# A change to a kernel

A Trainium2 kernel in raw Bass. Each change is traced through the code before it is run; then its result is given, and at the end why.

## The inputs

From the reference program:

~~~python
kernel_name = 'mk_cond_resid_d4_seqx_r2_4a7519'
~~~

The reference program's inputs, by name, type and shape:

~~~text
x: float32 [16, 512, 512]
cond_1024: float32 [16, 512]
itok_BxS_2_50255: int32 [16, 512]
L0_cond_conv_b: float32 [512]
L0_cond_Wp: float32 [512, 128]
L0_cond_bp: float32 [128]
L0_cond_Ws: float32 [512, 64]
L0_cond_bs: float32 [64]
L0_cond_A_log: float32 [64]
L0_cond_dt_log: float32 [64]
L0_cond_Wo: float32 [64, 512]
L0_cond_bo: float32 [512]
L1_cond_Wx: float32 [512, 2048]
L1_cond_Wh: float32 [512, 2048]
L1_cond_b: float32 [2048]
L2_cond_time_maa_k: float32 [512]
L2_cond_time_maa_r: float32 [512]
L2_cond_w_recept: float32 [512, 512]
L2_cond_w_key: float32 [16, 512, 1024]
L2_cond_w_value: float32 [16, 1024, 512]
~~~

## The kernel

This version passes the check below. Parts that the changes do not touch are left out, as marked.

~~~python
from contextlib import ExitStack
import concourse.bass as bass
from concourse import mybir
F32 = mybir.dt.float32
I32 = mybir.dt.int32
F32R = mybir.dt.float32r
ALU = mybir.AluOpType
ACT = mybir.ActivationFunctionType
AX = mybir.AxisListType
P = 128
B, T, D = 16, 512, 512
KD = D // P
H = 512
N_STATE = 64
TAPS = 16
NTOK = B * T
STEPS = 8
TILE = STEPS * B
NTILE = T // STEPS
HALO = (TAPS - 1) * B
WIN = HALO + TILE
E = 16
FF = 1024
KF = FF // P
CAP = max(4, NTOK // E)
GCOLS = 4 * P
MIX = 512
# ... lines 28 to 33 stand in the diff
        self.nc, self.top, self.last, self.made = nc, 0, 0, 0
        self.base = -(-nc.sbuf_base // 32) * 32
        ctx.enter_context(nc.sbuf_tensor("slab", [P, self.SLAB // 4], F32))
    def __call__(self, *shape, dt=F32, at=None):
# ... lines 38 to 40 left out
        self.last = self.top if at is None else at
        if at is None:
            self.top += -(-size // 32) * 32
        assert self.top <= self.SLAB, self.top
        self.made += 1
        return self.nc.alloc_sbuf_tensor_at(f"buf{self.made}", [P, *shape], dt, offset=self.base + self.last)[:]
def build(nc, ins, out):
    x2_d = nc.dram_tensor("x2_scratch", (KD, P, NTOK), F32, kind="Internal").ap()
    xw_d = nc.dram_tensor("input_gates_scratch", (2, KD, TILE, GCOLS), F32, kind="Internal").ap()
    r_d = nc.dram_tensor("gate_scratch", (KD, P, NTOK), F32, kind="Internal").ap()
    slot_d = nc.dram_tensor("slot_scratch", (NTOK,), I32, kind="Internal").ap()
    rows_d = nc.dram_tensor("expert_in_scratch", (E * CAP, D), F32, kind="Internal").ap()
    y_d = nc.dram_tensor("expert_out_scratch", (E * CAP + 1, D), F32, kind="Internal").ap()
    with ExitStack() as ctx:
        carve = Carver(nc, ctx)
        banks = [ctx.enter_context(nc.psum_tensor(f"bank{i}", [P, 512], F32)) for i in range(8)]
        ident = carve(P)
        cond = carve(KD, B)
# ... lines 59 to 77 stand in the diff
    expert_no = carve(E, SEG)
    slot_base = carve(E, SEG)
    onehot = carve(E, SEG)
    segment = carve(E, SEG)
    count = carve(E, SEG)
    before = carve(P)
    offset = carve(E)
    slot_f = carve(SEG)
    slot_i = carve(SEG).bitcast(I32)
    psum_off = banks[0]
# ... lines 88 to 107 stand in the diff
            src = slot_d.rearrange("(b c t) -> t b c", b=B, t=STEPS)
# ... lines 109 to 119 stand in the diff
            nc.gpsimd.iota(expert_no, pattern=[[1, E], [0, SEG]], base=0, channel_multiplier=0,
                           allow_small_or_imprecise_dtypes=True).then_inc(consts, 1)
            nc.gpsimd.iota(slot_base, pattern=[[CAP, E], [0, SEG]], base=-1 - E * CAP, channel_multiplier=0,
                           allow_small_or_imprecise_dtypes=True).then_inc(consts, 1)
            pool.wait_ge(consts, 5)
            nc.gpsimd.affine_select(out=ident, in_=ident, compare_op=ALU.not_equal, fill=1.0, base=0,
                                    pattern=[[-1, P]], channel_multiplier=1).then_inc(consts, 1)
            nc.gpsimd.affine_select(out=before, in_=before, compare_op=ALU.is_ge, fill=1.0, base=0,
                                    pattern=[[-1, P]], channel_multiplier=1).then_inc(consts, 1)
            nc.gpsimd.memset(segment[:, :, 0:1], 0.0).then_inc(consts, 1)
        @block.tensor
        def _(pe):
            pe.wait_ge(consts, 8)
            pe.wait_ge(steps, 6)
            nc.tensor.matmul(psum_off[:, 0:E], before, count[:, :, SEG - 1], start=True,
                             stop=True).then_inc(offsets_made, 1)
        @block.vector
        def _(dve):
            v = nc.vector
            dve.wait_ge(ids_landed, 16)
            v.tensor_scalar(hashed, ids, E - 1, None, ALU.bitwise_and).then_inc(steps, 1)
            dve.wait_ge(steps, 1)
            v.tensor_scalar(ids, hashed, float(HASH), None, ALU.mult).then_inc(steps, 1)
            dve.wait_ge(steps, 2)
            v.tensor_scalar(hashed, ids, E - 1, None, ALU.bitwise_and).then_inc(steps, 1)
            dve.wait_ge(steps, 3)
            v.tensor_copy(expert, hashed).then_inc(steps, 1)
            dve.wait_ge(steps, 4)
            dve.wait_ge(consts, 8)
            v.tensor_tensor(onehot, expert.unsqueeze(1).broadcast_to([P, E, SEG]), expert_no,
                            ALU.is_equal).then_inc(steps, 1)
            dve.wait_ge(steps, 5)
            v.tensor_tensor_scan(count.rearrange("p e i -> p (e i)"), segment.rearrange("p e i -> p (e i)"),
                                 onehot.rearrange("p e i -> p (e i)"), 0.0, ALU.mult, ALU.add).then_inc(steps, 1)
            dve.wait_ge(offsets_made, 1)
            v.tensor_copy(offset, psum_off[:, 0:E]).then_inc(steps, 1)
            dve.wait_ge(steps, 7)
            v.tensor_tensor(count, count, offset.unsqueeze(2).broadcast_to([P, E, SEG]),
                            ALU.add).then_inc(steps, 1)
            dve.wait_ge(steps, 8)
            v.scalar_tensor_tensor(out=onehot, in0=count, scalar=float(CAP), in1=onehot, op0=ALU.is_le,
                                   op1=ALU.mult).then_inc(steps, 1)
            v.tensor_tensor(count, count, slot_base, ALU.add).then_inc(steps, 1)
            dve.wait_ge(steps, 10)
            v.tensor_tensor(count, count, onehot, ALU.mult).then_inc(steps, 1)
            dve.wait_ge(steps, 11)
# ... lines 166 to 179 stand in the diff
    center = [carve(KD, TILE) for _ in range(2)]
    conv = [carve(KD, TILE) for _ in range(2)]
# ... lines 182 to 192 stand in the diff
    pre_ifg, pre_o = carve(3 * P), carve(P)
    sig_if, sig_o = carve(2, P), carve(P)
    gcand, cell, term_f, term_i, tanh_cT = [carve(P) for _ in range(5)]
    c_gate, z_abs, z_exp, z_ln, z_relu, drive_b = [carve(TILE)[0:N_STATE] for _ in range(6)]
    y = carve(TILE)[0:N_STATE + 1]
    drive = carve(B, STEPS)[0:N_STATE]
    state = carve(B, STEPS)[0:N_STATE]
# ... lines 200 to 206 stand in the diff
             "pre_g_ready", "pre_o_ready", "if_ready", "g_ready", "o_ready", "terms_ready", "c_ready",
             "tc_ready", "xw_summed", "xw_ready", "soft_abs", "sp_passed", "pool_passed"]
    s = {n: ctx.enter_context(nc.semaphore("rc_" + n)) for n in names}
    window_landed, center_landed, laid_landed, x2_stored, xw_stored = (
        [ctx.enter_context(nc.semaphore(f"rc_{n}{i}")) for i in range(2)]
# ... lines 212 to 222 stand in the diff
    PROJECT_AT, INPUTS_AT, SOFT_AT, SCAN_AT, OUTPUTS_AT = 0, 1, 0, 6, 7
    def tiles(eng, body):
        for n in range(2):
            body(n, 0, n, 3)
# ... lines 227 to 233 left out
    with nc.Block() as block:
        @block.sync
        def _(sp):
# ... lines 237 to 241 left out
            def load_window(m, par):
                if later(m, 2):
                    sp.wait_ge(s["conv_done"], KD * TAPS * (m - 1))
                sp.dma_start(window[par], x_dram[:, :, bass.ds(m * TILE - HALO, WIN)])\
                    .then_inc(window_landed[par], 16)
            def lay_out(m, par):
                def out(q):
                    sp.wait_ge(s["xw_ready"], KD * m + q + 1)
                    sp.dma_start(xw_d[par, q], xw[:, q, :]).then_inc(xw_stored[q % 2], 16)
                def back(q):
                    sp.wait_ge(xw_stored[q % 2], 32 * m + 16 * (q // 2) + 16)
                    sp.dma_start(laid[par][32 * q:32 * q + B, :, :],
                                 xw_d[par, q].rearrange("(t b) n -> b t n", b=B)).then_inc(laid_landed[par], 16)
                out(0)
                for q in range(1, KD):
                    out(q)
# ... lines 258 to 273 stand in the diff
            load_center(2, 0)
            def tile(n, pair, par, ahead):
                if ahead == 3:
                    load_center(n + 3, 1 - par)
# ... lines 278 to 281 left out
                sp.dma_start(x2_d.rearrange("c p n -> p c n")[:, :, bass.ds(n * TILE, TILE)], x2[par])\
# ... lines 283 to 288 left out
        @block.gpsimd
        def _(pool):
            g = nc.gpsimd
            g.memset(window[0][:, :, 0:HALO], 0.0).then_inc(s["bufs_zeroed"], 1)
            g.memset(window[1][:, :, 0:HALO - TILE], 0.0).then_inc(s["bufs_zeroed"], 1)
            g.memset(cell, 0.0).then_inc(s["bufs_zeroed"], 1)
            g.memset(state, 0.0).then_inc(s["bufs_zeroed"], 1)
            for par in range(2):
                g.memset(laid[par], 0.0).then_inc(s["bufs_zeroed"], 1)
# ... lines 298 to 305 stand in the diff
            def split_low(n, par):
                pool.wait_ge(s["x1_hi_ready"], n + 1)
                if later(n, 2):
# ... lines 309 to 314 stand in the diff
                if later(n, 2):
                    pool.wait_ge(x2_stored[par], 16 * pair)
                for st in range(STEPS):
                    pool.wait_ge(s["hT_ready"], STEPS * n + st + 2)
                    cols = slice(st * B, (st + 1) * B)
                    g.tensor_tensor(x2[par][:, :, cols], x1[par][:, :, cols], hT[(st + 1) % 2][:, :, 0:B], ALU.add)\
                        .then_inc(s["hT_free"], 1)
# ... lines 322 to 327 stand in the diff
            def project(n, par):
                pe.wait_ge(s["conv_done"], KD * TAPS * (n + 1))
                if later(n, 1):
                    pe.wait_ge(s["drive_ready"], n)
                for k in range(KD):
                    last = mm(proj_ps, wp[:, k, :], conv[par][:, k, :], start=k == 0, stop=k == KD - 1)
                last.then_inc(s["proj_done"], 1)
            def inputs(n, par):
                pe.wait_ge(center_landed[par], 16 * (n // 2 + 1) if isinstance(n, int) else 8 * (n - par) + 16)
                pe.wait_ge(s["soft_abs"], n + 1)
                for k in range(KD):
                    last = mm(u_ps, ws[:, k, :], center[par][:, k, :], start=k == 0,
                              stop=k == KD - 1)
                last.then_inc(s["u_done"], 1)
            def outputs(n, par):
                pe.wait_ge(s["y_ready"], n + 1)
                for m in range(KD):
                    last = mm(out_ps[:, m * P:(m + 1) * P], wo[:, m * P:(m + 1) * P], y, start=True, stop=True)
                last.then_inc(s["out_done"], 1)
            def input_products(n, par, start, count):
                for i in range(start, start + count):
                    q, k, part = i // (KD * 3), i // 3 % KD, i % 3
                    cols = slice(q * GCOLS, (q + 1) * GCOLS)
                    if i == 0:
                        pe.wait_ge(s["x1_split"], n + 1)
                    if k == 0 and part == 0 and (later(n, 1) or q >= 2):
                        pe.wait_ge(s["xw_ready"], KD * n + q - 1)
                    last = mm(xw_ps[q % 2][:, :], (x1_lo if part == 2 else x1_hi)[par][:, k, :],
                              (wx_lo if part == 1 else wx_hi)[:, k, cols], start=k == 0 and part == 0,
# ... lines 357 to 371 stand in the diff
                    pe.wait_ge(s["hT_ready"], STEPS * n + st + 1)
                    for bank, c0, c1, done_sem in ((ifg_ps, 0, 3 * P, "ifg_done"), (o_gate_ps, 3 * P, 4 * P, "o_done")):
                        for k in range(KD):
                            for j in range(KD):
                                last = mm(bank[32 * j:32 * j + 32, 0:c1 - c0], hT[st % 2][:, k, :],
                                          wh[:, k, j * GCOLS + c0:j * GCOLS + c1], start=k == 0, stop=k == KD - 1,
                                          skip_group_check=True)
                        last.then_inc(s[done_sem], 1)
# ... lines 380 to 382 left out
                    input_products(n + 1, 1 - par, done, first)
                    pe.wait_ge(s["c_ready"], STEPS * n + st + 1)
                    nc.tensor.transpose(cell_turned[:, 0:P], cell, ident).then_inc(s["c_turned"], 1)
                    input_products(n + 1, 1 - par, done + first, second)
                    pe.wait_ge(s["o_ready"], STEPS * n + st + 1)
                    nc.tensor.transpose(o_turned[:, 0:P], sig_o, ident).then_inc(s["o_turned"], 1)
                    input_products(n + 1, 1 - par, done + first + second, share - first - second)
# ... lines 390 to 397 left out
        @block.scalar
        def _(act):
            a = nc.scalar.activation
            def soft_first(n):
# ... lines 402 to 404 left out
                a(c_gate, proj_ps[N_STATE:2 * N_STATE, :], ACT.Tanh, bias=bp_c).then_inc(s["gate_c_ready"], 1)
                a(z_relu, proj_ps[0:N_STATE, :], ACT.Relu, bias=bp_b)
                a(z_abs, proj_ps[0:N_STATE, :], ACT.Abs, bias=bp_b).then_inc(s["soft_abs"], 1)
# ... lines 408 to 411 left out
                a(z_ln, z_exp, ACT.Ln, bias=1.0).then_inc(s["soft_ready"], 1)
            def split_high(n, par):
                act.wait_ge(s["x1_ready"], n + 1)
# ... lines 415 to 421 stand in the diff
            for i in range(2):
                a(scratch[:, i:i + 1], scratch[:, i:i + 1], ACT.Exp, scale=-1.0).then_inc(s["soft_exp"], 1)
# ... lines 424 to 430 stand in the diff
                soft_first(n)
                soft_last(n)
                split_high(n, n)
# ... lines 434 to 452 left out
        @block.vector
        def _(dve):
            v = nc.vector
            def convolve(n, pair, par, lots):
                if 0 in lots:
                    dve.wait_ge(window_landed[par], 16 * (pair + 1))
                    if later(n, 2):
                        dve.wait_ge(s["proj_done"], n - 1)
                for i in lots:
                    for k in range(KD):
                        src = window[par][:, k, i * B:i * B + TILE]
                        if i == 0:
                            v.tensor_scalar(conv[par][:, k, :], src, taps[:, k, 0:1], conv_b[:, k:k + 1], ALU.mult,
                                            ALU.add).then_inc(s["conv_done"], 1)
                        else:
                            dve.wait_ge(s["conv_done"], KD * TAPS * n + KD * (i - 1) + k + 1)
                            v.scalar_tensor_tensor(out=conv[par][:, k, :], in0=src, scalar=taps[:, k, i:i + 1],
                                                   in1=conv[par][:, k, :], op0=ALU.mult,
                                                   op1=ALU.add).then_inc(s["conv_done"], 1)
            def scan(n):
# ... lines 473 to 476 left out
                v.scalar_tensor_tensor(out=drive.rearrange("p b t -> p t b"),
                                       in0=u_ps.rearrange("p (t b) -> p t b", b=B),
                                       scalar=bs, in1=drive_b.rearrange("p (t b) -> p t b", b=B), op0=ALU.add,
                                       op1=ALU.mult).then_inc(s["drive_ready"], 1)
                dve.wait_ge(s["drive_ready"], n + 1)
                v.scalar_tensor_tensor(out=drive[:, :, 0], in0=state[:, :, STEPS - 1], scalar=decay,
# ... lines 483 to 489 left out
                v.scalar_tensor_tensor(out=y[0:N_STATE].rearrange("p (t b) -> p t b", b=B),
                                       in0=state.rearrange("p b t -> p t b"), scalar=delta,
# ... lines 492 to 497 left out
                v.tensor_tensor(x1[par].rearrange("p k n -> p (k n)"), out_ps[:, :],
                                center[par].rearrange("p k n -> p (k n)"), ALU.add).then_inc(s["x1_ready"], 1)
            def keep_inputs(n, q):
# ... lines 501 to 507 stand in the diff
            v.scalar_tensor_tensor(out=scratch[:, 2:3], in0=a_log, scalar=0.0, in1=scratch[:, 1:2], op0=ALU.max,
                                   op1=ALU.add).then_inc(s["small_ready"], 1)
            dve.wait_ge(s["small_ready"], 6)
            v.tensor_tensor(scratch[:, 3:4], delta, scratch[:, 2:3], ALU.mult).then_inc(s["small_ready"], 1)
            dve.wait_ge(s["small_ready"], 7)
            v.tensor_scalar(decay, scratch[:, 3:4], -1.0, 1.0, ALU.mult, ALU.add).then_inc(s["small_ready"], 1)
            dve.wait_ge(s["small_ready"], 8)
            nc.vector.memset(y[N_STATE:], 1.0).then_inc(s["y_ones"], 1)
            dve.wait_ge(s["bufs_zeroed"], 8)
            flat = decays.rearrange("p b t -> p (b t)")
            v.tensor_scalar(flat, flat, decay, None, ALU.mult).then_inc(s["small_ready"], 1)
            dve.wait_ge(s["small_ready"], 9)
            convolve(0, 0, 0, range(TAPS))
            for k in range(KD):
                dve.wait_ge(s["wx_hi_ready"], k + 1)
                v.tensor_tensor(wx_lo[:, k, :], wx_raw[:, k, :], wx_hi[:, k, :].bitcast(F32), ALU.subtract)\
# ... lines 524 to 534 stand in the diff
                for st in range(STEPS):
                    t1 = STEPS * n + st + 1
                    dve.wait_ge(s["ifg_done"], t1)
                    v.tensor_tensor(pre_ifg[:, 0:2 * P], ifg_ps[:, 0:2 * P], laid[par][:, st, 0:2 * P], ALU.add)\
# ... lines 539 to 555 left out
                    if ahead >= 1 and st in KEEP_AT:
                        keep_inputs(n + 1, KEEP_AT[st])
# ... lines 558 to 561 left out
                    if ahead >= 3:
                        convolve(n + 3, pair + 1 + par, 1 - par, (2 * st, 2 * st + 1))
            tiles(dve, tile)
def mix_phase(nc, ctx, ins, carve, banks, keep, x2_d, r_d, rows_d):
    ident, cond, slot = keep["ident"], keep["cond"], keep["slot"]
    wr = carve(KD, D)
# ... lines 568 to 573 left out
    rows = [carve(SUB, D) for _ in range(2)]
    index = [[carve(1).bitcast(I32) for _ in range(SUB)] for _ in range(2)]
    r_ps, t_ps = banks[0:4], banks[4:8]
    names = ["weights_landed", "halo_ready", "shift_ready", "xk_ready", "xr_ready", "r_summed", "gate_ready",
             "rows_turned", "rows_ready", "index_ready", "passed"]
    s = {n: ctx.enter_context(nc.semaphore("mx_" + n)) for n in names}
    landed, gate_stored, scattered = ([ctx.enter_context(nc.semaphore(f"mx_{n}{i}")) for i in range(2)]
# ... lines 581 to 587 left out
    x2v, rv = x2_d.rearrange("c p n -> p c n"), r_d.rearrange("c p n -> p c n")
    with nc.Block() as block:
        @block.sync
        def _(sp):
            sp.dma_start(wr, ins["wr"]).then_inc(s["weights_landed"], 16)
            sp.dma_start(maa_k, ins["maa_k"]).then_inc(s["weights_landed"], 16)
            sp.dma_start(maa_r, ins["maa_r"]).then_inc(s["weights_landed"], 16)
            def tile(n, pair, par, first):
                if not first:
                    sp.wait_ge(s["xr_ready"], KD * (n - 1))
                if first and par == 0:
                    sp.dma_start(win[0][:, :, B:], x2v[:, :, 0:MIX]).then_inc(landed[0], 16)
                else:
                    sp.dma_start(win[par], x2v[:, :, bass.ds(n * MIX - B, B + MIX)]).then_inc(landed[par], 16)
            tiles(sp, tile)
            for par in range(2):
                sp.wait_ge(landed[par], 16 * NMIX // 2)
        @block.gpsimd
        def _(pool):
            nc.gpsimd.tensor_copy(win[0][:, :, 0:B], cond).then_inc(s["halo_ready"], 1)
            def tile(n, pair, par, first):
                if not first:
                    pool.wait_ge(scattered[par], 16 * SUB * pair)
                    pool.sem_inc(s["passed"], 1)
                for u in range(SUB):
                    nc.gpsimd.tensor_copy(index[par][u], slot[:, bass.ds(n * SUB + u, 1)])\
                        .then_inc(s["index_ready"], 1)
                pool.wait_ge(s["index_ready"], SUB * n + SUB)
                for u in range(SUB):
                    pool.wait_ge(s["rows_ready"], SUB * n + u + 1)
                    pool.sem_inc(s["passed"], 1)
                    nc.gpsimd.indirect_dma_start(
                        out=rows_d, out_offset=bass.IndirectOffsetOnAxis(ap=index[par][u], axis=0),
                        in_=rows[par][:, u, :], in_offset=None, bounds_check=E * CAP - 1,
                        oob_is_err=False).then_inc(scattered[par], 16)
            tiles(pool, tile)
            for par in range(2):
                pool.wait_ge(scattered[par], 16 * SUB * (NMIX // 2))
        @block.tensor
        def _(pe):
            pe.wait_ge(s["weights_landed"], 48)
            def tile(n, pair, par, first):
                for u in range(SUB):
# ... lines 631 to 633 left out
                    for k in range(KD):
                        last = nc.tensor.transpose(t_ps[u][:, k * P:(k + 1) * P], xk[par][:, k, u * P:(u + 1) * P],
                                                   ident)
                    last.then_inc(s["rows_turned"], 1)
                pe.wait_ge(s["xr_ready"], KD * (n + 1))
                for m in range(KD):
                    if not (first and par == 0):
                        pe.wait_ge(s["gate_ready"], KD * n + m - KD + 1)
                    for k in range(KD):
                        last = nc.tensor.matmul(r_ps[m][:, :], wr[:, k, m * P:(m + 1) * P], xr[par][:, k, :],
                                                start=k == 0, stop=k == KD - 1)
                    last.then_inc(s["r_summed"], 1)
            tiles(pe, tile)
        @block.scalar
        def _(act):
            def tile(n, pair, par, first):
                if not first:
                    act.wait_ge(scattered[par], 16 * SUB * pair)
                for u in range(SUB):
                    act.wait_ge(s["rows_turned"], SUB * n + u + 1)
                    nc.scalar.activation(rows[par][:, u, :], t_ps[u][:, :], ACT.Copy).then_inc(s["rows_ready"], 1)
                if not first:
                    act.wait_ge(gate_stored[par], 16 * pair)
                for m in range(KD):
                    act.wait_ge(s["r_summed"], KD * n + m + 1)
                    nc.scalar.activation(gate[par][:, m, :], r_ps[m][:, :], ACT.Sigmoid).then_inc(s["gate_ready"], 1)
                act.wait_ge(s["gate_ready"], KD * n + KD)
                act.dma_start(rv[:, :, bass.ds(n * MIX, MIX)], gate[par]).then_inc(gate_stored[par], 16)
            tiles(act, tile)
            for par in range(2):
                act.wait_ge(gate_stored[par], 16 * NMIX // 2)
        @block.vector
        def _(dve):
            v = nc.vector
            dve.wait_ge(s["weights_landed"], 48)
            dve.wait_ge(s["halo_ready"], 1)
            def tile(n, pair, par, first):
                dve.wait_ge(landed[par], 16 * (pair + 1))
                v.tensor_tensor(shift[par], win[par][:, :, 0:MIX], win[par][:, :, B:], ALU.subtract)\
                    .then_inc(s["shift_ready"], 1)
                dve.wait_ge(s["shift_ready"], n + 1)
                for dst, maa, done, used, per in ((xk, maa_k, "xk_ready", "rows_turned", SUB),
                                                  (xr, maa_r, "xr_ready", "r_summed", KD)):
                    if not first:
                        dve.wait_ge(s[used], per * (n - 1))
                    for k in range(KD):
                        v.scalar_tensor_tensor(out=dst[par][:, k, :], in0=shift[par][:, k, :],
                                               scalar=maa[:, k:k + 1], in1=win[par][:, k, B:], op0=ALU.mult,
                                               op1=ALU.add).then_inc(s[done], 1)
            tiles(dve, tile)
def split_products(nc, out, left, right, first, last):
    nc.tensor.matmul(out, left[0], right[0], start=first, stop=False)
    nc.tensor.matmul(out, left[0], right[1], start=False, stop=False)
    return nc.tensor.matmul(out, left[1], right[0], start=False, stop=last)
def expert_phase(nc, ctx, ins, carve, banks, keep, rows_d, y_d):
    ident = keep["ident"]
    NS = CAP // P
    wk_raw, wv_raw = carve(KD, FF), carve(KF, D)
    wk_hi, wk_lo = carve(KD, FF, dt=F32R), carve(KD, FF, dt=F32R)
    wv_hi, wv_lo = carve(KF, D, dt=F32R), carve(KF, D, dt=F32R)
    rows = [carve(NS, D) for _ in range(2)]
    xT_hi, xT_lo = ([carve(KD, CAP, dt=F32R) for _ in range(2)] for _ in range(2))
    relu = [carve(CAP) for _ in range(2)]
    square = [carve(CAP) for _ in range(2)]
    hid_hi, hid_lo = carve(KF, CAP, dt=F32R), carve(KF, CAP, dt=F32R)
    y = [carve(D) for _ in range(2)]
    t_ps, h_ps, y_ps = banks[0:2], banks[2:6], banks[6:8]
# ... lines 701 to 703 left out
    s = {n: ctx.enter_context(nc.semaphore("ex_" + n)) for n in names}
    landed, stored = ([ctx.enter_context(nc.semaphore(f"ex_{n}{i}")) for i in range(2)]
                      for n in ("rows_landed", "y_stored"))
    def experts(eng, body):
        for e in range(2):
            body(e, e)
        with eng.Fori(1, E // 2 - 1) as pair:
            for par in range(2):
                body(2 * pair + par, par)
        for e in range(E - 2, E):
# ... lines 714 to 716 left out
    def is_last(e):
        return isinstance(e, int) and e == E - 1
    with nc.Block() as block:
        @block.sync
        def _(sp):
            def load_rows(e, par):
                if later(e, 2):
                    sp.wait_ge(s["turned"], KD * (e - 1))
                src = rows_d[bass.ds(e * CAP, CAP), :].rearrange("(a p) d -> p a d", p=P)
                sp.dma_start(rows[par], src).then_inc(landed[par], 16)
            load_rows(0, 0)
            def one(e, par):
                if later(e, 1):
                    sp.wait_ge(s["wk_ready"], KD * e)
                sp.dma_start(wk_raw, ins["wk"][:, bass.ds(e * KD, KD), :]).then_inc(s["wk_landed"], 16)
                if not is_last(e):
                    load_rows(e + 1, 1 - par)
                if later(e, 1):
                    sp.wait_ge(s["wv_ready"], KF * e)
                sp.dma_start(wv_raw, ins["wv"][:, bass.ds(e * KF, KF), :]).then_inc(s["wv_landed"], 16)
            experts(sp, one)
        @block.gpsimd
        def _(pool):
            def one(e, par):
                for a in range(NS):
                    pool.wait_ge(s["y_ready"], NS * e + a + 1)
                    pool.dma_start(y_d[bass.ds(e * CAP + a * P, P), :], y[a % 2]).then_inc(stored[a % 2], 16)
            experts(pool, one)
            for par in range(2):
                pool.wait_ge(stored[par], 16 * E * NS // 2)
        @block.tensor
        def _(pe):
            def turn(e, par):
                pe.wait_ge(landed[par], 16 * (e // 2 + 1) if isinstance(e, int) else 8 * (e - par) + 16)
                for k in range(KD):
                    if later(e, 1) or k >= 2:
                        pe.wait_ge(s["xT_ready"], KD * e + k - 1)
                    for a in range(NS):
                        last = nc.tensor.transpose(t_ps[k % 2][:, a * P:(a + 1) * P],
                                                   rows[par][:, a, k * P:(k + 1) * P], ident)
                    last.then_inc(s["turned"], 1)
            turn(0, 0)
            def one(e, par):
                pe.wait_ge(s["wk_ready"], KD * (e + 1))
                pe.wait_ge(s["xT_ready"], KD * (e + 1))
                for f in range(KF):
# ... lines 763 to 765 left out
                    for k in range(KD):
                        last = split_products(nc, h_ps[f % 4][:, :], (wk_hi[:, k, cols], wk_lo[:, k, cols]),
                                              (xT_hi[par][:, k, :], xT_lo[par][:, k, :]), k == 0, k == KD - 1)
                    last.then_inc(s["h_summed"], 1)
# ... lines 770 to 773 left out
                for a in range(NS):
# ... lines 775 to 777 left out
                    for f in range(KF):
                        last = split_products(nc, y_ps[a % 2][:, :], (hid_hi[:, f, cols], hid_lo[:, f, cols]),
                                              (wv_hi[:, f, :], wv_lo[:, f, :]), f == 0, f == KF - 1)
                    last.then_inc(s["y_summed"], 1)
            experts(pe, one)
        @block.scalar
# ... lines 784 to 815 left out
        @block.vector
# ... lines 817 to 848 left out
def mask_phase(nc, ctx, ins, carve, banks, keep, x2_d, r_d, y_d, out):
    ident, cond, slot = keep["ident"], keep["cond"], keep["slot"]
# ... lines 851 to 853 left out
    rows = [carve(D) for _ in range(4)]
# ... lines 855 to 865 left out
    t_ps = banks[0:2]
    names = ["index_ready", "passed", "turned", "gated_ready", "x3_ready", "places_made", "abs_ready", "inv_ready", "pi_ready",
             "half_ready", "rv_ready", "limit_ready", "cum_ready", "chosen_ready", "level_ready", "masked_ready", "final_ready"]
    s = {n: ctx.enter_context(nc.semaphore("mk_" + n)) for n in names}
    gathered = [ctx.enter_context(nc.semaphore(f"mk_gathered{i}")) for i in range(4)]
    landed, stored = ([ctx.enter_context(nc.semaphore(f"mk_{n}{i}")) for i in range(2)] for n in ("landed", "stored"))
# ... lines 872 to 879 left out
    def units(eng, body):
# ... lines 881 to 885 left out
        for par in range(2):
            body(NU - 2 + par, par, NU // 2 - 1, "last")
    x3_flat = x3.rearrange("p c b t -> p (c b t)")
    x2v, rv_d = x2_d.rearrange("c p n -> p c n"), r_d.rearrange("c p n -> p c n")
# ... lines 890 to 892 left out
    with nc.Block() as block:
        @block.sync
        def _(sp):
            def tile(n, quad, i, first):
                if not (first and i < 2):
                    sp.wait_ge(s["x3_ready"], n - 1)
                sp.dma_start(x2[i % 2], x2v[:, :, bass.ds(n * P, P)]).then_inc(landed[i % 2], 16)
                sp.dma_start(gate[i % 2], rv_d[:, :, bass.ds(n * P, P)]).then_inc(landed[i % 2], 16)
            tiles(sp, tile)
            def unit(u, par, pair, kind):
                sp.wait_ge(s["final_ready"], u + 1)
                sp.dma_start(out[:, bass.ds(u * T, T)], final[par]).then_inc(stored[par], 16)
            units(sp, unit)
            for par in range(2):
                sp.wait_ge(stored[par], 16 * NU // 2)
        @block.gpsimd
        def _(pool):
            g = nc.gpsimd
            g.iota(places, pattern=[[1, T + 1]], base=0, channel_multiplier=0,
# ... lines 912 to 915 left out
            def tile(n, quad, i, first):
# ... lines 917 to 922 left out
                g.indirect_dma_start(out=rows[i], out_offset=None, in_=y_d,
# ... lines 924 to 933 left out
        @block.tensor
        def _(pe):
            def tile(n, quad, i, first):
                pe.wait_ge(gathered[i], 16 * (quad + 1))
                if not (first and i < 2):
                    pe.wait_ge(s["gated_ready"], n - 1)
                for k in range(KD):
                    last = nc.tensor.transpose(t_ps[i % 2][:, k * P:(k + 1) * P], rows[i][:, k * P:(k + 1) * P], ident)
                last.then_inc(s["turned"], 1)
            tiles(pe, tile)
        @block.scalar
        def _(act):
            act.wait_ge(s["places_made"], 4)
            act.wait_ge(s["x3_ready"], NTILE)
            def absolute(u, par, kind):
                if kind != "first":
                    act.wait_ge(s["masked_ready"], u - 1)
                nc.scalar.activation(ax[par][:, 0:T], x3_of(u), ACT.Abs,
                                     accum_out=total[:, par:par + 1]).then_inc(s["abs_ready"], 1)
            def unit(u, par, pair, kind):
                if kind == "first" and par == 0:
                    absolute(0, 0, "first")
                act.wait_ge(s["inv_ready"], u + 1)
                if kind != "first":
                    act.wait_ge(s["masked_ready"], u - 1)
                nc.scalar.activation(pi[par], ax[par][:, 0:T], ACT.Exp, scale=inv[:, par:par + 1],
                                     accum_out=pi_sum[:, par:par + 1]).then_inc(s["pi_ready"], 1)
                if not (kind == "last" and par == 1):
                    absolute(u + 1, 1 - par, "first" if kind == "first" and par == 0 else "mid")
            units(act, unit)
        @block.vector
        def _(dve):
            v = nc.vector
            def tile(n, quad, i, first):
# ... lines 968 to 973 left out
                for k in range(KD):
                    dst = x3[:, k, :, bass.ds(n * STEPS, STEPS)].rearrange("p b t -> p t b")
                    last = v.tensor_tensor(dst, gated[par][:, k, :].rearrange("p (t b) -> p t b", b=B),
                                           x2[par][:, k, :].rearrange("p (t b) -> p t b", b=B), ALU.add)
                last.then_inc(s["x3_ready"], 1)
# ... lines 979 to 987 left out
            def unit(u, par, pair, kind):
# ... lines 989 to 997 left out
                if not (kind == "last" and par == 1):
# ... lines 999 to 1012 left out
def kernel(**inputs):
# ... lines 1014 to 1017 left out
    def gate_blocks(w):
        lead = w.shape[:-1]
        by_gate = w.reshape(lead + (4, KD, P))[..., (0, 1, 3, 2), :, :]
        return _np.swapaxes(by_gate, -3, -2).reshape(lead + (4 * H,))
    arrays = {
        "xT": a["x"].transpose(2, 1, 0).reshape(KD, P, NTOK),
        "ids": a["itok_BxS_2_50255"].reshape(P, NTOK // P),
        "condT": a["cond_1024"].T,
        "Wh": gate_blocks(a["L1_cond_Wh"]), "Wx": gate_blocks(a["L1_cond_Wx"]), "b": gate_blocks(a["L1_cond_b"]),
        "Wp": a["L0_cond_Wp"], "Ws": a["L0_cond_Ws"], "Wo": a["L0_cond_Wo"], "conv_b": a["L0_cond_conv_b"],
# ... lines 1028 to 1034 left out
    ins = {k: nc.dram_tensor("in_" + k, v.shape, mybir.dt.from_np(v.dtype), kind="ExternalInput").ap()
# ... lines 1036 to 1038 left out
        ins[k] = ins[k].rearrange("(k p) n -> p k n", p=P)
    ins["bo"] = ins["bo"].rearrange("(o n) -> o n", o=1)
    for k in ("conv_b", "maa_k", "maa_r"):
        ins[k] = ins[k].rearrange("(k p) -> p k", p=P)
    for k in ("bs", "A_log", "dt_log"):
        ins[k] = ins[k].rearrange("(p o) -> p o", o=1)
# ... lines 1045 to 1051 left out
~~~

## The check

Each version is built for the chip and then run in the instruction-level simulator with its race detector on. The run must end, and the outputs must be finite and agree with the reference within bounds. A version can fail by a data race, a semaphore race, a deadlock, NaN or inf, wrong values, a read of memory that it has not written, or a refusal by the build. The simulator fills memory that was never written with NaN and refuses most reads of bytes that still belong to an earlier tile.

## Change 1, to the kernel above

~~~diff
--- before.py
+++ after.py
@@ -28,6 +28,7 @@
 NMIX = NTOK // MIX
 SUB = MIX // P
 HASH = 5099 % E
+ZROWS = 4
 class Carver:
     SLAB = 212800
     def __init__(self, nc, ctx):
@@ -59,19 +60,37 @@
         slot = carve(NTILE).bitcast(I32)
         keep = dict(ident=ident, cond=cond, slot=slot)
         base = carve.top
-        route_phase(nc, ctx, ins, carve, banks, keep, slot_d, rows_d, y_d)
-        carve.top = base
-        recur_phase(nc, ctx, ins, carve, banks, keep, x2_d, xw_d)
+        early = early_weights(nc, ctx, ins, carve)
+        after_early = carve.top
+        route_phase(nc, ctx, ins, carve, banks, keep, early, slot_d)
+        carve.top = after_early
+        recur_phase(nc, ctx, ins, carve, banks, keep, early, x2_d, xw_d, rows_d, y_d)
         carve.top = base
         mix_phase(nc, ctx, ins, carve, banks, keep, x2_d, r_d, rows_d)
         carve.top = base
         expert_phase(nc, ctx, ins, carve, banks, keep, rows_d, y_d)
         carve.top = base
         mask_phase(nc, ctx, ins, carve, banks, keep, x2_d, r_d, y_d, out)
-def route_phase(nc, ctx, ins, carve, banks, keep, slot_d, rows_d, y_d):
+def early_weights(nc, ctx, ins, carve):
+    w = {"wh": carve(KD, 4 * H), "wx_hi": carve(KD, 4 * H, dt=F32R)}
+    w["wx_raw"] = carve(KD, 4 * H, at=carve.last)
+    w["xw_bias"] = carve(KD, GCOLS)
+    w["wp"], w["ws"] = carve(KD, 2 * N_STATE), carve(KD, N_STATE)
+    w["wo"] = carve(D)[0:N_STATE + 1]
+    w["conv_b"] = carve(KD)
+    for name in ("bp_b", "bp_c", "bs", "a_log", "dt_log"):
+        w[name] = carve(1)[0:N_STATE]
+    w["small_loads"] = [
+        (w["conv_b"], ins["conv_b"]), (w["wp"], ins["Wp"]), (w["ws"], ins["Ws"]), (w["wo"][0:N_STATE], ins["Wo"]),
+        (w["wo"][N_STATE:], ins["bo"]), (w["bp_b"], ins["bp"][0]), (w["bp_c"], ins["bp"][1]), (w["bs"], ins["bs"]),
+        (w["a_log"], ins["A_log"]), (w["dt_log"], ins["dt_log"]),
+        (w["xw_bias"], ins["b"].partition_broadcast(P).rearrange("p (k n) -> p k n", k=KD))]
+    for name in ("small_landed", "wx_landed", "wh_landed"):
+        w[name] = ctx.enter_context(nc.semaphore("early_" + name))
+    return w
+def route_phase(nc, ctx, ins, carve, banks, keep, early, slot_d):
     SEG = NTOK // P
     ident, cond, slot = keep["ident"], keep["cond"], keep["slot"]
-    zeros = carve(4 * D)
     ids = carve(SEG).bitcast(I32)
     hashed = carve(SEG).bitcast(I32)
     expert = carve(SEG)
@@ -88,20 +107,13 @@
     def sem(name):
         return ctx.enter_context(nc.semaphore(name))
     ids_landed, cond_landed = sem("rt_ids_landed"), sem("rt_cond_landed")
-    zeroed, consts, steps = sem("rt_zeroed"), sem("rt_consts"), sem("rt_vector_steps")
-    zero_stored, offsets_made = sem("rt_zero_stored"), sem("rt_offsets_made")
+    consts, steps, offsets_made = sem("rt_consts"), sem("rt_vector_steps"), sem("rt_offsets_made")
     slots_stored, slots_landed = sem("rt_slots_stored"), sem("rt_slots_landed")
-    NZERO = E * CAP // (4 * P)
     with nc.Block() as block:
         @block.sync
         def _(sp):
             sp.dma_start(ids, ins["ids"]).then_inc(ids_landed, 16)
             sp.dma_start(cond, ins["condT"]).then_inc(cond_landed, 16)
-            sp.wait_ge(zeroed, 1)
-            for z in range(NZERO):
-                sp.dma_start(rows_d[z * 4 * P:(z + 1) * 4 * P, :].rearrange("(p r) d -> p (r d)", r=4),
-                             zeros).then_inc(zero_stored, 16)
-            sp.dma_start(y_d[E * CAP:E * CAP + 1, :], zeros[0:1, 0:D]).then_inc(zero_stored, 16)
             sp.wait_ge(steps, 13)
             sp.dma_start(slot_d.rearrange("(p i) -> p i", p=P), slot_i).then_inc(slots_stored, 16)
             sp.wait_ge(slots_stored, 16)
@@ -109,11 +121,15 @@
             for t in range(STEPS):
                 sp.dma_start(slot[t * B:(t + 1) * B, :], src[t], allow_slow_non_contiguous=True).then_inc(slots_landed, 16)
             sp.wait_ge(slots_landed, 16 * STEPS)
-            sp.wait_ge(zero_stored, 16 * (NZERO + 1))
             sp.wait_ge(cond_landed, 16)
+        @block.scalar
+        def _(act):
+            for dst, src in early["small_loads"]:
+                act.dma_start(dst, src).then_inc(early["small_landed"], 16)
+            act.dma_start(early["wx_raw"], ins["Wx"]).then_inc(early["wx_landed"], 16)
+            act.dma_start(early["wh"], ins["Wh"]).then_inc(early["wh_landed"], 16)
         @block.gpsimd
         def _(pool):
-            nc.gpsimd.memset(zeros, 0.0).then_inc(zeroed, 1)
             nc.gpsimd.memset(ident, 0.0).then_inc(consts, 1)
             nc.gpsimd.memset(before, 0.0).then_inc(consts, 1)
             nc.gpsimd.memset(segment, 1.0).then_inc(consts, 1)
@@ -166,14 +182,15 @@
             v.tensor_reduce(slot_f, count.rearrange("p e i -> p i e"), AX.X, ALU.add).then_inc(steps, 1)
             dve.wait_ge(steps, 12)
             v.tensor_scalar(slot_i, slot_f, float(E * CAP), None, ALU.add).then_inc(steps, 1)
-def recur_phase(nc, ctx, ins, carve, banks, keep, x2_d, xw_d):
+def recur_phase(nc, ctx, ins, carve, banks, keep, early, x2_d, xw_d, rows_d, y_d):
     ident, cond = keep["ident"], keep["cond"]
     taps = cond
-    wh = carve(KD, 4 * H)
-    wx_hi = carve(KD, 4 * H, dt=F32R)
+    wh, wx_hi, wx_raw, xw_bias, wp, ws, wo, conv_b, bp_b, bp_c, bs, a_log, dt_log = (
+        early[n] for n in ("wh", "wx_hi", "wx_raw", "xw_bias", "wp", "ws", "wo", "conv_b", "bp_b", "bp_c", "bs",
+                           "a_log", "dt_log"))
+    small_landed, small_loads = early["small_landed"], 16 * len(early["small_loads"])
     wx_lo = carve(KD, 4 * H, dt=F32R)
-    wx_raw = carve(KD, 4 * H, at=carve.last)
-    xw_bias = carve(KD, GCOLS)
+    zeros = carve(ZROWS * D)
     xw = carve(KD, GCOLS)
     laid = [carve(STEPS, GCOLS) for _ in range(2)]
     window = [carve(KD, WIN) for _ in range(2)]
@@ -182,11 +199,7 @@
     x1 = [carve(KD, TILE) for _ in range(2)]
     x1_hi, x1_lo = ([carve(KD, TILE, dt=F32R) for _ in range(2)] for _ in range(2))
     x2 = [carve(KD, TILE) for _ in range(2)]
-    wp = carve(KD, 2 * N_STATE)
-    ws = carve(KD, N_STATE)
-    wo = carve(D)[0:N_STATE + 1]
-    conv_b = carve(KD)
-    bp_b, bp_c, bs, a_log, dt_log, delta, decay = [carve(1)[0:N_STATE] for _ in range(7)]
+    delta, decay = carve(1)[0:N_STATE], carve(1)[0:N_STATE]
     scratch = carve(8)[0:N_STATE]
     decays = carve(B, STEPS)[0:N_STATE]
     hT = [carve(KD, 32) for _ in range(2)]
@@ -200,7 +213,7 @@
     ifg_ps, o_gate_ps, cell_turned, o_turned = banks[0:4]
     xw_ps = banks[4:6]
     proj_ps, u_ps, out_ps = banks[6][:, 0:TILE], banks[6][0:N_STATE, TILE:2 * TILE], banks[7]
-    names = ["weights_landed", "wx_landed", "wx_hi_ready", "wx_ready", "bufs_zeroed", "y_ones",
+    names = ["zeros_made", "zero_stored", "wx_hi_ready", "wx_ready", "bufs_zeroed", "y_ones",
              "small_ready", "conv_done", "proj_done", "u_done", "gate_c_ready", "soft_exp", "soft_ready",
              "bt_ready", "drive_ready", "carry_added", "state_ready", "y_ready", "out_done", "x1_ready",
              "x1_hi_ready", "x1_split", "hT_free", "hT_ready", "c_turned", "o_turned", "ifg_done", "o_done", "pre_if_ready",
@@ -212,11 +225,6 @@
         for n in ("window_landed", "center_landed", "laid_landed", "x2_stored", "xw_stored"))
     x_dram = ins["xT"]
     NLOOP = (NTILE - 4) // 2
-    weights = [(taps, ins["condT"]), (conv_b, ins["conv_b"]),
-               (wp, ins["Wp"]), (ws, ins["Ws"]), (wo[0:N_STATE], ins["Wo"]), (wo[N_STATE:], ins["bo"]),
-               (bp_b, ins["bp"][0]), (bp_c, ins["bp"][1]), (bs, ins["bs"]),
-               (a_log, ins["A_log"]), (dt_log, ins["dt_log"]),
-               (xw_bias, ins["b"].partition_broadcast(P).rearrange("p (k n) -> p k n", k=KD)), (wh, ins["Wh"])]
     PRODUCTS = [5, 5, 9, 9, 9, 9, 2, 0]
     BEFORE_CELL, BEFORE_O = 4, 1
     KEEP_AT = {2: 0, 3: 1, 4: 2, 6: 3}
@@ -258,16 +266,10 @@
                     back(q - 1)
                 back(KD - 1)
             sp.wait_ge(s["bufs_zeroed"], 6)
-            for dst, src in weights[:2]:
-                sp.dma_start(dst, src).then_inc(s["weights_landed"], 16)
             sp.dma_start(window[0][:, :, HALO:], x_dram[:, :, 0:TILE]).then_inc(window_landed[0], 16)
             sp.dma_start(window[1][:, :, HALO - TILE:], x_dram[:, :, 0:2 * TILE]).then_inc(window_landed[1], 16)
-            for dst, src in weights[2:-1]:
-                sp.dma_start(dst, src).then_inc(s["weights_landed"], 16)
             for m in range(2):
                 load_center(m, m)
-            sp.dma_start(wx_raw, ins["Wx"]).then_inc(s["wx_landed"], 16)
-            sp.dma_start(*weights[-1]).then_inc(s["weights_landed"], 16)
             for m in (2, 3):
                 load_window(m, m % 2)
             lay_out(0, 0)
@@ -298,8 +300,8 @@
             for par in range(2):
                 g.memset(hT[par], 0.0).then_inc(s["hT_free"], 1)
             g.memset(decays, 1.0).then_inc(s["bufs_zeroed"], 1)
+            g.memset(zeros, 0.0).then_inc(s["zeros_made"], 1)
             pool.wait_ge(s["hT_free"], 2)
-            pool.wait_ge(s["weights_landed"], 16 * len(weights))
             g.tensor_copy(hT[0][:, :, 0:B], cond).then_inc(s["hT_ready"], 1)
             pool.wait_ge(s["bufs_zeroed"], 7)
             g.memset(decays[:, :, 0:1], 0.0).then_inc(s["bufs_zeroed"], 1)
@@ -309,6 +311,11 @@
                     pool.wait_ge(s["xw_summed"], KD * n - KD)
                 g.tensor_tensor(x1_lo[par], x1[par], x1_hi[par].bitcast(F32), ALU.subtract)\
                     .then_inc(s["x1_split"], 1)
+            pool.wait_ge(s["zeros_made"], 1)
+            for z in range(0, E * CAP, ZROWS * P):
+                pool.dma_start(rows_d[z:z + ZROWS * P, :].rearrange("(p r) d -> p (r d)", r=ZROWS), zeros)\
+                    .then_inc(s["zero_stored"], 16)
+            pool.dma_start(y_d[E * CAP:E * CAP + 1, :], zeros[0:1, 0:D]).then_inc(s["zero_stored"], 16)
             for n in range(2):
                 split_low(n, n)
             def tile(n, pair, par, ahead):
@@ -322,6 +329,7 @@
                 if ahead >= 2:
                     split_low(n + 2, par)
             tiles(pool, tile)
+            pool.wait_ge(s["zero_stored"], 16 * (E * CAP // (ZROWS * P) + 1))
         @block.tensor
         def _(pe):
             mm = nc.tensor.matmul
@@ -357,15 +365,17 @@
                               stop=k == KD - 1 and part == 2)
                     if k == KD - 1 and part == 2:
                         last.then_inc(s["xw_summed"], 1)
-            pe.wait_ge(s["weights_landed"], 16 * len(weights))
+            pe.wait_ge(small_landed, small_loads)
             pe.wait_ge(s["bufs_zeroed"], 8)
             pe.wait_ge(s["y_ones"], 1)
             for n in range(2):
                 project(n, n)
                 inputs(n, n)
                 outputs(n, n)
-            pe.wait_ge(s["wx_ready"], KD)
-            input_products(0, 0, 0, 3 * KD * KD)
+                if n == 0:
+                    pe.wait_ge(s["wx_ready"], KD)
+                    input_products(0, 0, 0, 3 * KD * KD)
+            pe.wait_ge(early["wh_landed"], 16)
             def tile(n, pair, par, ahead):
                 done = 0
                 for st in range(STEPS):
@@ -415,7 +425,7 @@
                 if later(n, 2):
                     act.wait_ge(s["xw_summed"], KD * n - KD)
                 a(x1_hi[par], x1[par], ACT.Copy).then_inc(s["x1_hi_ready"], 1)
-            act.wait_ge(s["weights_landed"], 16 * len(weights))
+            act.wait_ge(small_landed, small_loads)
             for i, src in enumerate((dt_log, a_log)):
                 a(scratch[:, i:i + 1], src, ACT.Abs).then_inc(s["small_ready"], 1)
             act.wait_ge(s["small_ready"], 2)
@@ -424,7 +434,7 @@
             act.wait_ge(s["soft_exp"], 2)
             for i in range(2):
                 a(scratch[:, i:i + 1], scratch[:, i:i + 1], ACT.Ln, bias=1.0).then_inc(s["small_ready"], 1)
-            act.wait_ge(s["wx_landed"], 16)
+            act.wait_ge(early["wx_landed"], 16)
             for k in range(KD):
                 a(wx_hi[:, k, :], wx_raw[:, k, :], ACT.Copy).then_inc(s["wx_hi_ready"], 1)
             for n in range(2):
@@ -501,7 +511,7 @@
                 dve.wait_ge(s["xw_summed"], KD * n + q + 1)
                 v.tensor_tensor(xw[:, q, :], xw_ps[q % 2][:, :], xw_bias[:, q, :], ALU.add)\
                     .then_inc(s["xw_ready"], 1)
-            dve.wait_ge(s["weights_landed"], 16 * len(weights))
+            dve.wait_ge(small_landed, small_loads)
             dve.wait_ge(s["small_ready"], 4)
             v.scalar_tensor_tensor(out=delta, in0=dt_log, scalar=0.0, in1=scratch[:, 0:1], op0=ALU.max,
                                    op1=ALU.add).then_inc(s["small_ready"], 1)
@@ -524,11 +534,12 @@
                     .then_inc(s["wx_ready"], 1)
             scan(0)
             add_block(0, 0)
-            convolve(1, 0, 1, range(TAPS))
+            convolve(1, 0, 1, range(TAPS - 4))
+            for q in range(KD):
+                keep_inputs(0, q)
+            convolve(1, 0, 1, range(TAPS - 4, TAPS))
             scan(1)
             add_block(1, 1)
-            for q in range(KD):
-                keep_inputs(0, q)
             convolve(2, 1, 0, range(TAPS))
             def tile(n, pair, par, ahead):
                 dve.wait_ge(laid_landed[par], 16 * KD * (pair + 1))
~~~

### Trace

1. The diff, hunk by hunk.
 - `ZROWS = 4` is added.
 - `early_weights` carves wh, wx_hi, wx_raw (`at=carve.last`), xw_bias, wp, ws, wo, conv_b and five small vectors, with three semaphores.
 - Route loses `zeros`, its memset, its stores and their waits. It gains ACT DMAs that load the early weights.
 - Recur takes the early buffers, still carves wx_lo itself, and adds `zeros` and the semaphores zeros_made and zero_stored.
 - SP loses all weight loads, the condT reload among them.
 - Pool gains the zero memset and 17 zero stores, and loses its weights wait.
 - PE moves `input_products(0, ...)` ahead of tile 1's projection and waits on wh_landed.
 - ACT and DVE wait on small_landed and wx_landed.
 - DVE moves `keep_inputs(0, q)` between tap 11 and tap 12 of `convolve(1)`.

2. Space. The new recur total, in bytes, is formed as follows.
 - ident, cond and slot: 1024.
 - wh, wx_hi, wx_lo: 98304, giving 99328.
 - xw_bias and xw: 16384, giving 115712. laid: 32768, giving 148480.
 - window (WIN 368): 11776, giving 160256.
 - center, conv, x1: 12288; x1_hi and x1_lo: 8192; x2: 4096, giving 184832.
 - wp, ws, wo: 5120; conv_b, seven small vectors, scratch, decays: 800; hT: 1024, giving 191776.
 - Gate buffers: 6144, giving 197920. Six TILE buffers plus y, drive, state: 4608, giving 202528.
 - zeros: 4*512*4 = 8192, giving 210720.
 The limit is 212800, so the assert holds with 2080 bytes left. Route holds about 80 KB of early buffers plus small tiles.

3. Do the early loads land under buffers that another phase uses? `carve.top = after_early` keeps recur's own buffers above them, and route's buffers are also above. A DMA still in flight when the route block ends therefore touches only early bytes. There are eleven small loads, so the target is 176. PE, ACT and DVE each wait on that full total before reading wp, ws, wo, biases, conv_b or xw_bias. wx has its own semaphore at 16, waited by ACT. wh has its own at 16, waited by PE before `tile`. The Trainium skill's DMA page says that only the full increment shows the data has landed, and these waits ask for full totals.

4. cond and taps. The removed reload wrote the same condT. Route's SP still issues `sp.dma_start(cond, ins["condT"])` and ends with `sp.wait_ge(cond_landed, 16)`, so Pool's hT copy and DVE's taps read landed data after that block.

5. Zero stores. E*CAP = 16*512 = 8192, with step 512: z = 0, 512, ..., 7680, which is 16 DMAs, plus one y_d row. The final wait is 16*(16+1) = 272, which matches. The source memset is covered by `pool.wait_ge(s["zeros_made"], 1)`. Each [128, 2048] source matches the (p r) d view with r=4. The stores finish inside recur, before mix scatters into rows_d.

6. Can the PE move deadlock?
 - PE runs project(0), inputs(0), outputs(0), then waits wx_ready 4. DVE produces that before scan(0), from ACT's wx_hi_ready, which ACT produces before soft_first(0).
 - `input_products(0)` then waits x1_split 1. That comes from Pool split_low(0) after ACT split_high(0), which follows DVE add_block(0,0).
 - For q=2 it waits xw_ready 1, for q=3 xw_ready 2. DVE reaches keep_inputs after twelve taps of convolve(1), which need only window 1.
 - PE then runs project(1), waiting conv_done 128. DVE reaches that after keep_inputs(0,3), whose xw_summed 4 is already coming from PE.
 - SP's load_window(3) wants conv_done 128, and lay_out follows it. Neither blocks the taps.
 The order is acyclic.

7. PSUM. xw_ps uses banks 4 and 5; proj_ps and u_ps share bank 6; out_ps is bank 7. Moving input_products adds no bank sharing. In q=0..3 the banks alternate 4,5,4,5, and q=2 waits until keep_inputs(0,0) has read bank 4. Tile 1's products at q=0 wait xw_ready 3, which covers bank 4's second read.

8. Split convolve. Tap 12 of tile 1 at k=0 waits conv_done 64 + 44 + 1 = 109, which is the increment of tap 11 at k=0. The sequence of increments is unchanged, since keep_inputs touches other semaphores.

9. Whose bytes does wx_raw name? The old code carved `wx_hi`, then `wx_lo`, then wx_raw with `at=carve.last`, so raw shared wx_lo's bytes. The new code has `w = {"wh": carve(KD, 4 * H), "wx_hi": carve(KD, 4 * H, dt=F32R)}` followed at once by `w["wx_raw"] = carve(KD, 4 * H, at=carve.last)`. The dict values are evaluated in order, so last is wx_hi's offset, 1024 + 32768 = 33792. wx_raw and wx_hi are the same bytes; wx_lo is a separate later region.

10. Following that through for k=0. ACT executes `a(wx_hi[:, k, :], wx_raw[:, k, :], ACT.Copy)`, in place: each fp32 weight is replaced by its F32R value. It increments wx_hi_ready to 1. DVE waits for that and executes `wx_raw[:, k, :] - wx_hi[:, k, :].bitcast(F32)`. Both operands now read the same rounded bytes, so wx_lo[:, 0, :] is exactly 0. The same holds for k=1, 2, 3. Everything is ordered and finite.

11. Consequence. input_products sums x1_hi·wx_hi, x1_hi·wx_lo and x1_lo·wx_hi. The middle term, the correction for the weights' rounding, vanishes on every tile, 0 to 63. The gates carry the F32R rounding error of Wx through 512 recurrent steps, then into the mask phase, whose chosen and level steps make discrete selections. A small error there can flip an element by its full value. The Trainium skill does not say how many bits F32R keeps, and the check's bounds are not printed.

12. Weighing. Space, the waits on moved loads, zero stores, PE/DVE order and PSUM all close. The one certain fault on every schedule is the alias of wx_raw onto wx_hi, which zeroes wx_lo with no race, NaN or refusal. The forecast is wrong values, with the remaining doubt being whether the bounds absorb the lost correction.

Verdict before the run: it gives wrong values (chance of passing: 30 in 100).

### Result

The version read memory that it had not written, or went out of bounds.

~~~text
RuntimeError: Attempt to read data for sbuf tensor buf6_54 (id: 12) accessed memory that's potentially conflicting with
  - buf5_53 (line 47, 
~~~

## Trying a fix

Step 9 found this alias. buf5 and buf6 are the fifth and sixth carves, wx_hi and wx_raw; line 47 is the Carver's allocation line, and the message is cut there. The repair must carve wx_lo between them, so that carve.last names wx_lo. No other printed carve uses carve.last.

~~~diff
--- before.py
+++ after.py
@@ -73,5 +73,5 @@
         mask_phase(nc, ctx, ins, carve, banks, keep, x2_d, r_d, y_d, out)
 def early_weights(nc, ctx, ins, carve):
-    w = {"wh": carve(KD, 4 * H), "wx_hi": carve(KD, 4 * H, dt=F32R)}
+    w = {"wh": carve(KD, 4 * H), "wx_hi": carve(KD, 4 * H, dt=F32R), "wx_lo": carve(KD, 4 * H, dt=F32R)}
     w["wx_raw"] = carve(KD, 4 * H, at=carve.last)
     w["xw_bias"] = carve(KD, GCOLS)
@@ -190,5 +190,5 @@
                            "a_log", "dt_log"))
     small_landed, small_loads = early["small_landed"], 16 * len(early["small_loads"])
-    wx_lo = carve(KD, 4 * H, dt=F32R)
+    wx_lo = early["wx_lo"]
     zeros = carve(ZROWS * D)
     xw = carve(KD, GCOLS)
~~~

ACT now writes wx_hi without touching wx_raw, and DVE reads each raw slice before writing wx_lo over it, as in the passing version. Recur keeps its total of 210720 bytes. Route starts 32768 bytes higher, at 112832, with ample room for its tiles. The waits on the early loads remain full totals, and the moved PE and DVE work stays acyclic. The doubt left is a fault that the early stop hid. Chance of passing: 90 in 100.

The patched version passed the check.

The pass confirms that carving `wx_lo` before `wx_raw` cures the fault, and that no other fault showed in this check; the patched version was not run on a chip. Carving `wx_lo` between `wx_hi` and `wx_raw` was one repair and not the only one, so "must" in the try is too strict: `wx_raw` needs only to take the offset of `wx_lo` and not that of `wx_hi`. The two hunks ran together, and neither was tested alone. The early loads, the zero stores in recur and the moved PE and DVE work all stay. The patch costs route 32768 bytes of room and gives up no overlap that the change made.

## Why change 1 failed

The rule comes from the page's check, which refuses most reads of bytes that still belong to an earlier tile, and from the message. The message names two buffers and no instruction; DVE's read of `wx_raw[:, k, :]` after ACT's copy is the likely one.

Sharing bytes is not refused by itself. Before the change `wx_raw` lay over `wx_lo`, and each slice was read under the raw name before `wx_lo` was written there.

A chip would be harmed too, by the code: the subtraction reads identical bytes, so `wx_lo` is zero and the correction is lost. The size of the error was not measured.

The trace in hindsight. Steps 9 and 10 reached the fault. Step 10's close, "Everything is ordered and finite", is true of the order and of the values, but it does not ask whether the read is allowed. The error is in step 12, "with no race, NaN or refusal", and in the forecast of wrong values. Step 12 assumed that the simulator would let `wx_raw` be read after `wx_hi` had been written there.

The check printed with the kernel says the simulator "refuses most reads of bytes that still belong to an earlier tile". Each `carve` makes its own named tensor through `alloc_sbuf_tensor_at`, so the two names are two tensors. That points to a refused read, met before any output is compared.

Step 11's lost correction is the same alias seen without the checker, and the patched version does not have it. The other counts hold on recount: 210720 bytes, 176 for the small loads, 272 for the zero stores, and 109 for tap 12. Step 1 is loose in one place: DVE's changed wait is on `small_landed` alone, and `wx_landed` is waited on by ACT.

To carry over. When a change reorders carves around `at=carve.last`, work out which buffer the alias now shares and whether any read under the old name follows a write under the new one. Under this checker most such reads are refused before wrong values can show.
